# A change to a kernel

A Trainium2 kernel in raw Bass. Each change is traced through the code before it is run; then its result is given, and at the end why.

## The inputs

The reference program's inputs, by name, type and shape:

~~~text
L0_attn_x: float32 [8, 512, 256]
L0_attn_ln_w: float32 [2, 256]
L0_attn_ln_b: float32 [2, 256]
L0_attn_in_proj_w: float32 [2, 1160, 256]
L0_attn_conv_w: float32 [2, 640, 4]
L0_attn_conv_b: float32 [2, 640]
L0_attn_dt_bias: float32 [2, 8]
L0_attn_A_log: float32 [2, 8]
L0_attn_D: float32 [2, 8]
L0_attn_rms_w: float32 [2, 512]
L0_attn_out_proj_w: float32 [2, 256, 512]
L0_ffn_gate_w: float32 [256, 8]
L0_ffn_gate_b: float32 [8]
L0_ffn_w1: float32 [8, 256, 2048]
L0_ffn_b1: float32 [8, 2048]
L0_ffn_w2: float32 [8, 1024, 256]
L0_ffn_b2: float32 [8, 256]
~~~

## The kernel

This version passes the check below. Parts that the changes do not touch are left out, as marked.

~~~python
from contextlib import ExitStack
import concourse.bass as bass
from concourse import mybir
F32 = mybir.dt.float32
F16 = mybir.dt.float16
I32 = mybir.dt.int32
U32 = mybir.dt.uint32
ALU = mybir.AluOpType
ACT = mybir.ActivationFunctionType
AX = mybir.AxisListType
P = 128
NB, T, D = 8, 512, 256
NK = T // P
KD = D // P
NH, HD, DS = 8, 64, 64
DI = NH * HD
NCT = DI // P
NC = NCT + 1
TAPS = 4
# ... lines 20 to 25 stand in the diff
NTILE = NTOK // P
W1N, W2N = KD * 2 * FF, NF * D
WEX = W1N + W2N
S1, S2 = 16.0, 32.0
# ... lines 30 to 34 left out
W_OTHER, W_MORE, E_MIN = D, D + 1, D + 2
WB = 3
NJ = (2 * NTOK) // P + NE - 1
# ... lines 38 to 45 left out
FIRST = ["ln0", "ln1"] + PLAIN[:-3] + ["ln0n", "ln1n", "z3"]
ONLY3 = ["t0", "t1", "lg", "rk"]
LAST_HB = 109
USES = {"a0": -1, "a1": 1, "o0": 2, "a2": 3, "o1": 4, "a3": 5, "o2": 6, "o3": 8}
# ... lines 50 to 55 stand in the diff
    eng.wait_ge(sem, count)
class Chain:
    def __init__(self, eng, sem, per, unit):
        self.eng, self.sem, self.base, self.per, self.n = eng, sem, per * unit, per, 0
    def link(self, ins):
        self.n += 1
        ins.then_inc(self.sem, 1)
        self.eng.wait_ge(self.sem, self.base + self.n)
# ... lines 64 to 69 left out
class Step:
    def __init__(self, u, half, layer, parity, fills, half_base, first=False, last=False, s3=False):
        self.u, self.h, self.layer, self.q = u, half, layer, parity
        self.fills, self.hb = fills, half_base
        self.first, self.last, self.s3 = first, last, s3
        self.epilogue = isinstance(u, int) and u >= MAMBA_UNITS
        self.next_layer = 1 if (layer == 1 or (isinstance(u, int) and u == NB - 1)) else 0
    def fill(self, name):
        p = self.fills.index(name)
        return p % 2, self.hb + p // 2
# ... lines 80 to 84 left out
        self.kq, self.n = k % 2, NK * self.u + self.k
        self.layer = st.next_layer if ahead else st.layer
        self.u6, self.st = (NCOUNT_Z * self.u), st
# ... lines 88 to 97 left out
    body(Step(0, 0, 0, 0, PLAIN, 7, first=True))
# ... lines 99 to 108 left out
    body(Step(15, 7, 1, 1, ONLY3, LAST_HB, last=True, s3=True))
    epilogue(Step(16, 8, 1, 0, ONLY3, LAST_HB + 2, s3=True))
def build(nc, x, w_in, conv_w, conv_b, ln_w, ln_b, dt_bias, a_log, d_skip, rms_w, w_out,
# ... lines 112 to 119 left out
    with ctx:
        def sb(name, shape, dt=F32):
            return ctx.enter_context(nc.sbuf_tensor(name, shape, dt))
        def sem(name):
            return ctx.enter_context(nc.semaphore(name))
        ident = sb("ident", [P, P])
# ... lines 126 to 130 left out
        half_neg = sb("half_neg", [P, NK])
        iota_e = sb("iota_e", [P, NE])
        qbase = sb("qbase", [P, NE])
        route = sb("route", [P, NTILE, 2])
        count = sb("count", [P, NE])
        last_count = sb("last_count", [P, NB])
# ... lines 137 to 144 left out
        def carver():
            at = [0]
            def carve(*shape, dt=F32, peek=False):
                n = 1
                for s in shape:
                    n *= s
                if dt is F16:
                    n //= 2
                ap = arena[:, at[0]:at[0] + n]
                assert at[0] + n <= ARENA, at[0] + n
                if not peek:
                    at[0] += n
                if dt is not F32:
                    ap = ap.bitcast(dt)
                if len(shape) == 2:
                    ap = ap.rearrange("p (a b) -> p a b", a=shape[0])
                elif len(shape) == 3:
                    ap = ap.rearrange("p (a b c) -> p a b c", a=shape[0], b=shape[1])
                elif len(shape) == 4:
                    ap = ap.rearrange("p (a b c d) -> p a b c d", a=shape[0], b=shape[1], c=shape[2])
                return ap
            return carve
        carve = carver()
# ... lines 168 to 174 stand in the diff
        cw, cb = carve(2, NC, TAPS), carve(2, NC)
        lnw, lnb = carve(MAMBA_UNITS + 1, KD), carve(MAMBA_UNITS + 1, KD)
        rmsw = carve(2, NCT)
        dtb, aneg, dsk = carve(2, NH), carve(2, NH), carve(2, NH)
        gw, gb = carve(KD, NE), carve(NE)
        hres = carve(2, NK, D)
        bT, cT = carve(2, T), carve(2, T)
        zs = carve(2, NK, DI)
        step_t, step_b = carve(2, P), carve(NK, NH * P)
# ... lines 184 to 189 left out
        y1, y2 = carve(2, NH, HD), carve(2, NH, HD)
        state, state_d = carve(2, NH, HD), carve(NH, HD)
        gT = carve(2, 2, NCT, P, dt=F16)
# ... lines 193 to 215 stand in the diff
        b1a, b1v = carve(NE, 2 * NF), carve(NE, NF)
# ... lines 217 to 226 left out
        nt, end = carve(NE), carve(NE)
# ... lines 228 to 235 left out
        total = carve(NTILE, D)
# ... lines 237 to 241 left out
        pa = [ctx.enter_context(nc.psum_tensor(f"pa{i}", [P, T], F32)) for i in range(2)]
        pe_ = [ctx.enter_context(nc.psum_tensor(f"pe{i}", [P, T], F32)) for i in range(2)]
        pt = ctx.enter_context(nc.psum_tensor("pt", [P, T], F32))
# ... lines 245 to 251 stand in the diff
        params = sem("params")
        prepared = sem("prepared")
        hln_in = [sem("hln_in0"), sem("hln_in1")]
        hres_in = [sem("hres_in0"), sem("hres_in1")]
# ... lines 256 to 259 left out
        a_free = [sem("a_free0"), sem("a_free1")]
        sp_in = sem("sp_in")
# ... lines 262 to 268 left out
        out_full, out_free = sem("out_full"), sem("out_free")
# ... lines 270 to 272 left out
        scan_done = sem("scan_done")
        wdt_ready = sem("wdt_ready")
# ... lines 275 to 283 left out
        g_ready = sem("g_ready")
# ... lines 285 to 291 stand in the diff
        r_var, r_rs, x1_ready = sem("r_var"), sem("r_rs"), sem("x1_ready")
        gap_ready, p2_ready = sem("gap_ready"), sem("p2_ready")
        oh_ready = sem("oh_ready")
        slot_ready = sem("slot_ready")
        scattered = [sem("scattered0"), sem("scattered1")]
        c_dve1, c_dve2, c_dve3 = sem("c_dve1"), sem("c_dve2"), sem("c_dve3")
        c_act, c_prep, c_pool = sem("c_act"), sem("c_prep"), sem("c_pool")
# ... lines 299 to 306 left out
        bias_ready = sem("bias_ready")
# ... lines 308 to 314 stand in the diff
        f_t_full, f_t_free = sem("f_t_full"), sem("f_t_free")
# ... lines 316 to 341 left out
        def _(sp):
# ... lines 343 to 380 left out
            sp.wait_ge(consts, N_CONSTS)
            for s in range(2):
                row = DUMMY + (2 + s) * P
                sp.dma_start(queue[row:row + P, :], zeros[:, :]).then_inc(stored[s], 16)
            def store_steps(v):
                sp.wait_ge(ex_ready, v + 1)
                sp.dma_start(step_rows[v % 2], step_t[0:NK * NH, v % 2]).then_inc(step_out, 16)
# ... lines 388 to 394 stand in the diff
            for k in range(NK):
                spread_steps(0, k)
# ... lines 397 to 408 stand in the diff
                    spread_steps(u + 1, 0)
                if 1 <= u <= NB:
                    sp.wait_ge(hx_ready, u)
                    sp.dma_start(rows(hx, u - 1), hres[:, 1 - q]).then_inc(hx_out[1 - q], 16)
                if 2 <= u < 2 + CLEAR_STEPS:
                    a, b = NTILE + (u - 2) * CLEAR, NTILE + (u - 1) * CLEAR
                    sp.dma_start(answer[a * P:b * P, :].rearrange("(j p) d -> p j d", p=P),
                                 zeros[:, 0:D].unsqueeze(1).to_broadcast([P, CLEAR, D])).then_inc(cleared, 16)
                if u > NB:
                    b = u - 1 - NB
                    sp.wait_ge(x1_ready, b + 1)
                    sp.dma_start(x1_rows[b * T:(b + 1) * T, :].rearrange("(k p) d -> p k d", p=P),
                                 x1b[:, 1 - q, :, 0:D]).then_inc(stored[1 - q], 16)
# ... lines 422 to 427 left out
            for e in range(NE):
                end_e = sp.value_load(plan_i[0:1, 3 * NJT + e:3 * NJT + e + 1], min_val=0, max_val=NTOK)
                sp.dma_start(queue[bass.ds(end_e + e * QROWS, P), :], zeros[:, :]).then_inc(padded, 16)
# ... lines 431 to 442 left out
            with sp.Fori(0, NJ // WB) as i:
                for r in range(WB):
# ... lines 445 to 449 left out
                    sp.dma_start(answer[bass.ds((WB * i + r) * P, P), :], yt[:, r]).then_inc(ans_out[r], 16)
            for b in range(NB):
                sp.wait_ge(f_out, b + 1)
                sp.dma_start(out[b * T:(b + 1) * T, :].rearrange("(k p) d -> p k d", p=P),
                             total[:, b * NK:(b + 1) * NK]).then_inc(out_done, 16)
            sp.wait_ge(out_done, 16 * NB)
        @block.tensor
        def _(pe):
            def fill(st, name, product):
                bank, before = st.fill(name)
                at_least(pe, a_free[bank], before)
                product(pa[bank]).then_inc(a_full[bank], 1)
            def s1_fill(st, name):
                l, vq = st.next_layer, 1 - st.q
                v = st.u + 1
                passes = [(d, ab) for d in range(KD) for ab in PASSES]
                if name[:2] == "ln":
                    d, ahead = int(name[2]), not (st.u == -1 and len(name) == 3) if isinstance(st.u, int) else True
                    w, wq = (st.u + 2, st.q) if ahead else (0, 0)
                    if d == 0:
                        pe.wait_ge(ln_done, w + 1)
                    def go(bank):
                        for k in range(NK):
# ... lines 473 to 480 stand in the diff
                    def go(bank):
                        for k in range(NK):
                            for n, (d, (a, b)) in enumerate(passes):
                                ins = pe.matmul(bank[:, k * NH:(k + 1) * NH], uT[:, vq, a, d, k * P:(k + 1) * P],
# ... lines 485 to 501 left out
            def s3_fill(st, name):
# ... lines 503 to 511 left out
                elif name == "lg":
                    for n in ("t0", "t1"):
                        bank, before = st.fill(n)
# ... lines 515 to 592 left out
            def chunk_d(c):
                pe.wait_ge(pt_free, c.use("o") + 1)
                at_least(pe, out_free, c.n)
                if not c.st.last:
                    if c.k == 0:
                        pe.wait_ge(ex_ready, c.u + 2)
                    elif c.k == 1:
                        pe.wait_ge(bs_ready, c.u + 2)
                elif c.k == 0:
                    pe.wait_ge(bs_ready, c.u + 1)
                passes = [(t, ab) for t in range(NCT) for ab in PASSES]
                for n, (t, (a, b)) in enumerate(passes):
                    ins = pe.matmul(OUT, gT[:, c.kq, a, t, :], wout[:, c.layer, b, t, :],
                                    start=(n == 0), stop=(n == len(passes) - 1))
                ins.then_inc(out_full, 1)
# ... lines 608 to 686 left out
            def epilogue(st):
                do_fills(st, ["t0"])
                do_fills(st, ["t1"])
# ... lines 690 to 697 stand in the diff
            def experts(i):
                v = pe.value_load(plan_i[0:1, bass.ds(i + 2 * NJT, 1)], min_val=0, max_val=1023)
# ... lines 700 to 741 left out
            ex_, _ = experts(0)
# ... lines 743 to 746 left out
            with pe.Fori(1, NJ // WB) as i:
                ex_, before = experts(i)
# ... lines 749 to 754 left out
            _, before = experts(NJ // WB)
            result(NJ // WB - 1, WB - 1, before)
        @block.scalar
        def _(act_e):
            e = act_e
            def wait_fill(st, name):
                bank, before = st.fill(name)
                e.wait_ge(a_full[bank], before + 1)
                return bank, before
            def ln_out(st, name):
                bank, _ = wait_fill(st, name)
# ... lines 766 to 775 stand in the diff
                bank, _ = wait_fill(st, c)
                at_least(e, xc_done, m - 1)
                ct = int(c[1])
                e.activation(acc[:, mq], pa[bank][:, :], ACT.Identity, scale=cw[:, l, ct, TAPS - 1:TAPS],
                             bias=cb[:, l, ct:ct + 1]).then_inc(acc_init, 1)
            def conv_silu(st, c):
                idx, ct, vq = CONV_ORDER.index(c), int(c[1]), 1 - st.q
                mq = (1 - st.q + idx) % 2
                bank, before = st.fill(c)
                e.wait_ge(a_free[bank], before + 1)
# ... lines 786 to 791 left out
            def z_silu(st, k):
                bank, _ = wait_fill(st, f"z{k}")
                e.activation(zs[:, 1 - st.q, k, :], pa[bank][:, :], ACT.Silu, scale=1.0 / S1).then_inc(a_free[bank], 1)
            def softplus(st):
# ... lines 796 to 802 stand in the diff
                v, vq = st.u + 1, 1 - st.q
                e.wait_ge(cs_full, v + 1)
                at_least(e, step_out, 16 * (v - 1))
                e.activation(step_t[0:NK * NH, vq, 1:P], STEP[:, 1:P], ACT.Exp)
                e.activation(ex[:, vq].rearrange("p s n -> p (s n)"), CS, ACT.Exp).then_inc(ex_ready, 1)
            def b_rows(st):
                e.wait_ge(btr_full, st.u + 2)
                e.activation(bs[:, 1 - st.q].rearrange("p k n -> p (k n)"), BTR, ACT.Copy).then_inc(bs_ready, 1)
            def chunk_a(c):
                n, kq = c.n, c.kq
                e.wait_ge(pt_full, c.use("a") + 1)
                at_least(e, xd_ready, n - 1)
                e.activation(xs[:, kq].rearrange("p h d -> p (h d)"), pt[:, :], ACT.Copy).then_inc(pt_free, 1)
            def chunk_c(c):
                kq = c.kq
                e.wait_ge(pt_full, c.use("o") + 1)
                e.activation(gT[:, kq, 0].rearrange("p c t -> p (c t)"), pt[:, :], ACT.Copy, scale=SG).then_inc(gh_ready, 1)
            def squares(c):
# ... lines 821 to 833 stand in the diff
            def ln_apply(w, wq):
                e.wait_ge(ln_rs, w + 1)
                for k in range(NK):
                    ins = e.activation(hln[:, wq, k, :], hln[:, wq, k, :], ACT.Identity, scale=rs[:, k:k + 1],
                                       bias=nb[:, k:k + 1])
                ins.then_inc(ln_done, 1)
            def x1_apply(st):
                wq = 1 - st.q
                e.wait_ge(r_rs, st.u - NB)
                before = st.h - 1 if wq == 1 else st.h
                e.wait_ge(stored[wq], 16 * before + 16)
                e.wait_ge(scattered[wq], 128 * (before - 4) + 16)
                e.sem_inc(hop, 1)
                for k in range(NK):
                    ins = e.activation(x1b[:, wq, k, 0:D], ob[:, wq, k, :], ACT.Identity, scale=rrs[:, k:k + 1],
                                       bias=rnb[:, k:k + 1])
                ins.then_inc(x1_ready, 1)
            def first_state(c):
                e.wait_ge(z_full, c.u6 + 1)
                e.activation(state[0:DS, 0].rearrange("p h d -> p (h d)"), pz[0:DS, :], ACT.Copy).then_inc(z_free, 1)
            def gap_tanh(st):
                e.wait_ge(gap_ready, st.u - NB)
# ... lines 856 to 862 left out
            def body(st):
# ... lines 864 to 878 left out
# ... lines 879 to 885 stand in the diff
# ... lines 886 to 891 left out
# ... lines 892 to 898 stand in the diff
# ... lines 899 to 904 left out
# ... lines 905 to 911 stand in the diff
# ... lines 912 to 918 left out
# ... lines 919 to 925 stand in the diff
# ... lines 926 to 1018 left out
        def _(dve):
            def ln_stats(w, hw, wq):
                ch = Chain(dve, c_dve1, 2, w)
# ... lines 1022 to 1032 left out
                dve.tensor_scalar(ve, mv[:, :, 1], EPS, None, ALU.add).then_inc(ln_var, 1)
            def wait_fill(st, name):
                bank, before = st.fill(name)
                dve.wait_ge(a_full[bank], before + 1)
                return bank, before
            def g_low(c):
                dve.wait_ge(gh_ready, c.n + 1)
                dve.scalar_tensor_tensor(gT[:, c.kq, 1].rearrange("p c t -> p (c t)"), pt[:, :], SG,
                                         gT[:, c.kq, 0].rearrange("p c t -> p (c t)"), ALU.mult,
                                         ALU.subtract).then_inc(pt_free, 1)
            def dt_first(st):
                l, v = st.next_layer, st.u + 1
                bank, _ = wait_fill(st, "dt")
                src = pa[bank][:, 0:NK * NH].rearrange("p (k h) -> p k h", k=NK)
                ins = dve.scalar_tensor_tensor(dtr, src, 1.0 / S1, dtb[:, l].unsqueeze(1).to_broadcast([P, NK, NH]),
# ... lines 1048 to 1059 stand in the diff
                m, mq = 5 * (st.u + 1) + idx, (1 - st.q + idx) % 2
                bank, _ = st.fill(c)
                dve.wait_ge(acc_init, m + 1)
                for s in range(1, TAPS):
                    ins = dve.scalar_tensor_tensor(acc[:, mq, s:T], pa[bank][:, 0:T - s],
                                                   cw[:, l, ct, TAPS - 1 - s:TAPS - s], acc[:, mq, s:T],
                                                   ALU.mult, ALU.add)
# ... lines 1067 to 1097 stand in the diff
                                  ALU.mult).then_inc(m_done, 1)
# ... lines 1099 to 1103 left out
            def chunk_b2(c):
                n, k, kq = c.n, c.k, c.kq
# ... lines 1106 to 1115 left out
            def next_state(c):
                k, kq = c.k, c.kq
                dve.wait_ge(z_full, c.u6 + 2 * k + 1)
                dve.wait_ge(sd_ready, 2 * c.u + k)
                dve.tensor_tensor(state[0:DS, kq], pz[0:DS].rearrange("p (h d) -> p h d", h=NH), state_d[0:DS],
                                  ALU.add).then_inc(z_free, 1)
# ... lines 1122 to 1128 stand in the diff
                dve.sem_inc(hop, 1)
                for k in range(NK):
                    ins = dve.bn_aggr(rmv[:, k, :], rst6[:, k, :])
# ... lines 1132 to 1134 left out
                dve.tensor_scalar(rve, rmv[:, :, 1], EPS, None, ALU.add).then_inc(r_var, 1)
                return ch
            def s3_top(st, ch):
                bank, before = wait_fill(st, "lg")
                src = pa[bank][:, 0:NK * NE].rearrange("p (k e) -> p k e", k=NK)
                dve.tensor_tensor(logit, src, gb.unsqueeze(1).to_broadcast([P, NK, NE]), ALU.add).then_inc(a_free[bank], 1)
                dve.wait_ge(a_free[bank], before + 1)
                dve.sem_inc(hop, 1)
                for k in range(NK):
                    ins = dve.max(top8[:, k, :], logit[:, k, :])
                ch.link(ins)
                dve.sem_inc(hop, 1)
# ... lines 1147 to 1161 stand in the diff
                wq = 1 - st.q
# ... lines 1163 to 1186 stand in the diff
                s1, s3 = not st.last, st.s3
                c = [Chunk(st, k) for k in range(NK + 1)]
# ... lines 1189 to 1196 stand in the diff
                chunk_b2(c[0])
                if st.first:
                    low_weights(1, late_w)
                if s1:
                    taps(st, "c0", ch1)
# ... lines 1202 to 1207 stand in the diff
                chunk_b1(c[1])
# ... lines 1209 to 1214 left out
                if s1 and s3:
# ... lines 1216 to 1221 stand in the diff
# ... lines 1222 to 1225 left out
                chunk_b2(c[2])
# ... lines 1227 to 1232 stand in the diff
                    s3_top(st, ch3)
                chunk_b2(c[3])
                if s1:
                    scan(c[4])
# ... lines 1237 to 1244 stand in the diff
                    ins = dve.scalar_tensor_tensor(w_split[:, 0, 1, a:b], w_raw[:, a:b], scale, w_split[:, 0, 0, a:b],
                                                   ALU.mult, ALU.subtract)
                if n == 3:
# ... lines 1248 to 1253 stand in the diff
                taps(st, "c4", ch1)
# ... lines 1255 to 1258 left out
                taps(st, "c3", ch1)
# ... lines 1260 to 1267 stand in the diff
                low_parts(2)
                s3_top(st, ch3)
                low_parts(3)
                s3_place(st, ch3)
            S1_LINKS = 1 + NC * (TAPS - 2)
            dve.wait_ge(consts, N_CONSTS)
            ln_stats(0, 0, 0)
            dve.wait_ge(params, 16 * N_PARAMS)
            dve.tensor_scalar(cw, cw, 1.0 / S1, None, ALU.mult)
            dve.tensor_scalar(rmsw, rmsw, S2 / SG, None, ALU.mult).then_inc(c_prep, 1)
            dve.wait_ge(c_prep, 2)
            dve.tensor_scalar(aneg, aneg, -1.0, None, ALU.mult)
# ... lines 1280 to 1283 left out
            def low_weights(l, done):
# ... lines 1285 to 1287 left out
                dve.tensor_tensor(wout[:, l, 1], wout_raw[l], wout[:, l, 0], ALU.subtract).then_inc(done, 1)
# ... lines 1289 to 1455 left out
        def _(pool):
# ... lines 1457 to 1494 left out
            def first_weights():
                for s in range(2):
                    pool.wait_ge(a_free[s], LAST_HB)
                load_weights(0)
            def split(e):
                p = e % 2
                for n in range(4):
                    for a, b, scale in quarter(n):
# ... lines 1503 to 1505 left out
                        ins = pool.tensor_tensor(low, raw, high, ALU.subtract)
                next_(ins)
                pool.sem_inc(w_have, 1)
# ... lines 1509 to 1532 stand in the diff
                at_least(pool, x1_ready, st.u - (NB + 1))
                link(pool.tensor_tensor(rrs, rve, half_neg[:, :], ALU.pow), r_pow, st.u - (NB + 1))
                pool.tensor_tensor(rnb, rnm, rrs, ALU.mult).then_inc(r_rs, 1)
            def scatter(m, mq, first, end_):
                if first == 0:
                    pool.wait_ge(slot_ready, m + 1)
                    pool.sem_inc(hop, 1)
                for n in range(first, end_):
                    pool.indirect_dma_start(queue, bass.IndirectOffsetOnAxis(ap=slot[:, mq, n:n + 1], axis=0),
                                            x1b[:, mq, n % NK, :], None).then_inc(scattered[mq], 16)
# ... lines 1543 to 1545 left out
            def x_dt(c):
                q, n, k, kq = c.q, c.n, c.k, c.kq
                pool.wait_ge(pt_free, c.use("a") + 1)
                at_least(pool, y_full, n - 1)
                pool.tensor_tensor(dtx[:, kq], xs[:, kq], by_head(dt_s[:, q, k]), ALU.mult).then_inc(dtx_ready, 1)
            def x_w(c):
                q, k, kq, u6 = c.q, c.k, c.kq, c.u6
                pool.wait_ge(pt_free, c.use("a") + 1)
                pool.wait_ge(wdt_ready, c.u + 1)
                at_least(pool, z_full, (u6 + 1) if k == 2 else (u6 - 1 - 2 * k))
                pool.tensor_tensor(xw[:, kq], xs[:, kq], by_head(wdt[:, q, k]), ALU.mult).then_inc(xw_ready, 1)
            def x_d(c):
                n, kq = c.n, c.kq
                at_least(pool, y_free, n - 1)
                pool.tensor_tensor(xd[:, kq], xs[:, kq], by_head(dsk[:, c.layer]), ALU.mult).then_inc(xd_ready, 1)
# ... lines 1561 to 1565 left out
            def add_xd(c):
                pool.wait_ge(z_free, c.u6 + 2 * c.k)
                pool.wait_ge(xd_ready, c.n + 1)
                pool.tensor_tensor(y1[:, c.kq], y1[:, c.kq], xd[:, c.kq], ALU.add).then_inc(ysum_ready, 1)
            def gated(c):
                n, k, kq = c.n, c.k, c.kq
                pool.wait_ge(y_free, n + 1)
                at_least(pool, ss_ready, n - 1)
                before = {0: -1, 1: 1, 2: 3, 3: 5}[k]
                if isinstance(c.u, int) and c.u == 0 and k < 2:
                    before = 0
                at_least(pool, pt_free, 8 * c.u + before if before or k >= 2 else 0)
                pool.tensor_tensor(g[:, kq], y2[:, kq], zs[:, c.q, k].rearrange("p (h d) -> p h d", h=NH),
# ... lines 1579 to 1589 stand in the diff
                old_state(c[1])
                if not st.first and not st.s3:
# ... lines 1592 to 1594 left out
                    rsqrt_x1(st)
# ... lines 1596 to 1601 stand in the diff
                old_state(c[2])
                add_xd(c[2])
                if not st.last:
                    rsqrt_ln(st.u + 2)
# ... lines 1606 to 1636 stand in the diff
                scatter(NB - 2, 0, 3, 4)
# ... lines 1638 to 1645 left out
            for e in range(1, NE):
                if e == 1:
                    pool.wait_ge(plan_done, 1)
                    for s in range(2):
                        pool.wait_ge(scattered[s], 16 * 2 * NK * (NB // 2) + 16)
                        pool.wait_ge(stored[s], 16 * NB + 16)
# ... lines 1652 to 1725 left out
~~~

## The check

Each version is built for the chip and then run in the instruction-level simulator with its race detector on. The run must end, and the outputs must be finite and agree with the reference within bounds. A version can fail by a data race, a semaphore race, a deadlock, NaN or inf, wrong values, a read of memory that it has not written, or a refusal by the build. The simulator fills memory that was never written with NaN and refuses most reads of bytes that still belong to an earlier tile. The race detector takes semaphore waits and drains, with what follows from them, as order. Queue order serves between TensorE's matmuls and transposes, except in the row-tile case below; on another engine it does not order a compute instruction's write after an earlier compute instruction's read, whatever the distance. It also counts as data races, when nothing orders them, two engines on one PSUM bank and 32-partition quadrant, reads included; two matmuls from different row tiles of one tiling mode into one bank and quadrant; and two Pool instructions in which different Q7 cores both read or both write the same 16 partitions, the cores being counted from each operand's start partition. A wait on an engine's compute instruction covers its earlier compute instructions. Most reads of SBUF or PSUM bytes last written under another tensor's name are refused, padding included.

## Change 1, to the kernel above

~~~diff
--- before.py
+++ after.py
@@ -20,6 +20,7 @@
 DPROJ = 2 * DI + 2 * DS + NH
 OX, OBC, ODT = DI, 2 * DI, 2 * DI + 2 * DS
 EPS = 1e-5
+DT_CAP = 20.0
 NE, FF = 8, 1024
 NF = FF // P
 NTOK = NB * T
@@ -50,6 +51,7 @@
 CONV_ORDER = ["c4", "c0", "c1", "c2", "c3"]
 MAMBA_UNITS = 2 * NB
 NCOUNT_Z = 2 * (NK - 1)
+SCANS = NH // 2
 def at_least(eng, sem, count):
     if isinstance(count, int) and count <= 0:
         return
@@ -168,7 +170,6 @@
         win = carve(2, 2, KD, DPROJ, dt=F16)
         hln = carve(2, NK, D)
         uT = carve(2, 2, KD, T, dt=F16)
-        uf = carve(KD, T)
         acc = carve(2, T)
         xcT = carve(2, NCT, T)
         wout = carve(2, 2, NCT, D, dt=F16)
@@ -193,23 +194,20 @@
         junk = carve(DI)
         wout_raw.append(carve(NCT, D, peek=True))
         x1T = carve(KD, T)
-        st6, mv, ve, rs, nm, nb = carve(NK, 6), carve(NK, 2), carve(NK), carve(NK), carve(NK), carve(NK)
-        rst6, rmv, rve, rrs, rnm, rnb = carve(NK, 6), carve(NK, 2), carve(NK), carve(NK), carve(NK), carve(NK)
-        ss, sve, srs = carve(2, NK), carve(NK), carve(NK)
-        dtr, nab, e1, l1 = carve(NK, NH), carve(NK, NH), carve(NK, NH), carve(NK, NH)
+        st6, ve, rs, nm, nb = carve(NK, 6), carve(NK), carve(NK), carve(NK), carve(NK)
+        rst6, rve, rrs, rnm, rnb = carve(NK, 6), carve(NK), carve(NK), carve(NK), carve(NK)
+        ss, sve, srs = carve(2, NK), carve(2, NK), carve(2, NK)
+        capped, e1, l1 = carve(NK, NH), carve(NK, NH), carve(NK, NH)
         dt_s, a_s = carve(2, NK, NH), carve(2, NK, NH)
         logit, top8 = carve(NK, NE), carve(NK, 8)
-        top_i, top_f = carve(NK, 8, dt=U32), carve(NK, 8)
+        top_i = carve(NK, 8, dt=U32)
         gap, p2 = carve(NK), carve(NK)
-        oh1, oh2, oh = carve(NK, NE), carve(NK, NE), carve(NK, NE)
-        pos, pick, base = carve(NK, NE), carve(2, NK, NE), carve(NK, NE)
-        pw = carve(NK, 2)
+        oh, base, pos = carve(NK, NE), carve(NK, NE), carve(NK, NE)
         slot = carve(2, 2 * NK, dt=U32)
         win_raw = carve(2, KD, DPROJ, peek=True)
         g = carve(2, NH, HD)
         ob = carve(2, NK, D)
         x1b = carve(2, NK, QW)
-        sgn, e_gt = carve(NK), carve(NK)
         carve = carver()
         w_raw = carve(WEX)
         w_split = carve(2, 2, WEX, dt=F16)
@@ -245,7 +243,24 @@
         pm = ctx.enter_context(nc.psum_tensor("pm", [P, T], F32))
         py = ctx.enter_context(nc.psum_tensor("py", [P, T], F32))
         pz = ctx.enter_context(nc.psum_tensor("pz", [P, T], F32))
-        CBT, IDENT4 = pe_[0][:, 0:P], pe_[1]
+        CBT, IDENT2 = pe_[0][:, 0:P], pe_[1][:, 0:2 * P]
+        at_small = [2 * P]
+        def small(*shape):
+            n = 1
+            for d in shape:
+                n *= d
+            ap = pe_[1][:, at_small[0]:at_small[0] + n]
+            at_small[0] += n
+            assert at_small[0] <= T
+            if len(shape) == 2:
+                ap = ap.rearrange("p (a b) -> p a b", a=shape[0])
+            elif len(shape) == 3:
+                ap = ap.rearrange("p (a b c) -> p a b c", a=shape[0], b=shape[1])
+            return ap
+        mv, rmv = small(NK, 2), small(NK, 2)
+        dtr, dt_p = small(NK, NH), small(NK, NH)
+        top_v, top_f, pair, picked = small(NK), small(NK, 2), small(NK, 2, NE), small(NK, 2, NE)
+        pw, sgn, e_gt, more = small(NK, 2), small(NK), small(NK), small(NK)
         CS, STEP, BTR = pm[:, 0:3 * NK * NH], pm[0:NK * NH, P:2 * P], pm[:, 0:NK * DS]
         OUT = pm[:, T - D:T]
         consts = sem("consts")
@@ -285,7 +300,6 @@
         ss_ready = sem("ss_ready")
         sve_ready, srs_ready = sem("sve_ready"), sem("srs_ready")
         ln_pow, r_pow = sem("ln_pow"), sem("r_pow")
-        h_ready = sem("h_ready")
         stored = [sem("stored0"), sem("stored1")]
         hx_ready = sem("hx_ready")
         hx_out = [sem("hx_out0"), sem("hx_out1")]
@@ -308,7 +322,7 @@
         glu_done = [sem("glu_done0"), sem("glu_done1")]
         hi_done = [sem("hi_done0"), sem("hi_done1")]
         high_w = sem("high_w")
-        uf_ready, ul_ready = sem("uf_ready"), sem("ul_ready")
+        u_scaled, uh_ready = sem("u_scaled"), sem("uh_ready")
         gh_ready = sem("gh_ready")
         late_w = sem("late_w")
         xq_in = [sem(f"xq_in{i}") for i in range(WB)]
@@ -388,7 +402,7 @@
                 sp.wait_ge(step_out, 16 * (v + 1))
             def spread_steps(v, k):
                 if v > 0:
-                    sp.wait_ge(scan_done, 2 * (NK * (v - 1) + k + 1))
+                    sp.wait_ge(scan_done, SCANS * (NK * (v - 1) + k + 1))
                 sp.dma_start(step_b[:, k], step_rows[v % 2, k * NH:(k + 1) * NH].rearrange("h t -> (h t)").unsqueeze(0)
                              .to_broadcast([P, NH * P])).then_inc(step_in[k], 16)
             store_steps(0)
@@ -397,12 +411,12 @@
             for u in range(MAMBA_UNITS + 1):
                 q = u % 2
                 if u < MAMBA_UNITS:
-                    at_least(sp, h_ready, u - 1)
+                    at_least(sp, out_free, NK * (u - 1))
                     if u >= 2:
                         sp.wait_ge(hx_out[q], 16 * (min(u - 2, NB - 2 + q) // 2 + 1))
                     sp.dma_start(hres[:, q], rows(x, u) if u < NB else rows(hx, u - NB)).then_inc(hres_in[q], 16)
                 if 1 <= u <= NB:
-                    sp.wait_ge(h_ready, u)
+                    sp.wait_ge(out_free, NK * u)
                     sp.dma_start(rows(h1, u - 1), ob[:, 1 - q]).then_inc(stored[1 - q], 16)
                 if u + 1 < MAMBA_UNITS:
                     store_steps(u + 1)
@@ -473,8 +487,9 @@
                             ins = pe.transpose(bank[:, k * P:(k + 1) * P], hln[:, wq, k, d * P:(d + 1) * P], ident[:, :])
                         return ins
                 elif name == "dt":
-                    pe.wait_ge(ul_ready, KD * (v + 1))
                     if isinstance(v, int) and v == 0:
+                        bank, before = st.fill("ln1")
+                        pe.wait_ge(a_free[bank], before + 1)
                         pe.wait_ge(prepared, 1)
                     if isinstance(v, int) and v == NB:
                         pe.wait_ge(late_w, 1)
@@ -690,8 +705,8 @@
                 do_fills(st, ["lg"])
                 do_fills(st, ["rk"])
             pe.wait_ge(consts, N_CONSTS)
-            for n in range(T // P):
-                pe.transpose(IDENT4[:, n * P:(n + 1) * P], ident[:, :], ident[:, :])
+            for n in range(2):
+                pe.transpose(IDENT2[:, n * P:(n + 1) * P], ident[:, :], ident[:, :])
             schedule(pe, body, prologue, epilogue)
             def part(p, hl, first, n):
                 return w_split[:, bass.ds(p, 1), hl, first:first + n].rearrange("p a b -> p (a b)")
@@ -766,10 +781,10 @@
                 d, ahead = int(name[2]), not (st.u == -1 and len(name) == 3) if isinstance(st.u, int) else True
                 w, wq = (st.u + 2, st.q) if ahead else (0, 0)
                 e.sem_inc(hop, 1)
-                for dst in (uT[:, wq, 0, d, :], uf[:, d, :]):
-                    ins = e.activation(dst, pa[bank][:, :], ACT.Identity,
-                                       scale=lnw[:, bass.ds(w, 1), d], bias=lnb[:, bass.ds(w, 1), d])
-                ins.then_inc(a_free[bank], 1)
+                e.activation(pa[bank][:, :], pa[bank][:, :], ACT.Identity, scale=lnw[:, bass.ds(w, 1), d],
+                             bias=lnb[:, bass.ds(w, 1), d]).then_inc(u_scaled, 1)
+                e.wait_ge(u_scaled, KD * w + (d + 1))
+                e.activation(uT[:, wq, 0, d, :], pa[bank][:, :], ACT.Copy).then_inc(uh_ready, 1)
             def conv_first(st, c):
                 idx = CONV_ORDER.index(c)
                 l, m, mq = st.next_layer, 5 * (st.u + 1) + idx, (1 - st.q + idx) % 2
@@ -796,7 +811,7 @@
                 v = st.u + 1
                 e.preload_act_table_set("natural_log_exp_and_others")
                 e.wait_ge(sp_in, v + 1)
-                e.activation(e1, nab, ACT.Exp).then_inc(c_act, 1)
+                e.activation(e1, capped, ACT.Exp).then_inc(c_act, 1)
                 e.wait_ge(c_act, v + 1)
                 e.activation(l1, e1, ACT.Ln, bias=1.0).then_inc(sp_ln, 1)
             def steps(st):
@@ -821,13 +836,8 @@
                 q, n, kq = c.q, c.n, c.kq
                 e.wait_ge(g_ready, n + 1)
                 at_least(e, ss_ready, n)
-                e.activation(junk, g[:, kq].rearrange("p h d -> p (h d)"), ACT.Square, scale=DI ** -0.5,
+                e.activation(junk, g[:, kq].rearrange("p h d -> p (h d)"), ACT.Square, scale=S2 * DI ** -0.5,
                              accum_out=ss[:, q, c.k:c.k + 1]).then_inc(ss_ready, 1)
-            def chunk_d(c):
-                if c.k == 0:
-                    e.wait_ge(stored[c.q], 16 * c.st.h + 16)
-                e.wait_ge(out_full, c.n + 1)
-                e.activation(ob[:, c.q, c.k, :], OUT, ACT.Copy, scale=1.0 / S2).then_inc(out_free, 1)
             def x1_out(st, d):
                 bank, _ = wait_fill(st, f"t{d}")
                 e.activation(x1T[:, d, :], pa[bank][:, :], ACT.Copy).then_inc(a_free[bank], 1)
@@ -879,7 +889,6 @@
                 if s1:
                     conv_silu(st, "c0")
                     conv_first(st, "c1")
-                chunk_d(c[0])
                 if s1:
                     conv_first(st, "c2")
                     conv_silu(st, "c1")
@@ -892,7 +901,6 @@
                 if s1:
                     conv_silu(st, "c2")
                     conv_first(st, "c3")
-                chunk_d(c[1])
                 if s3:
                     x1_out(st, 0)
                     x1_out(st, 1)
@@ -905,7 +913,6 @@
                 if s1:
                     z_silu(st, 1)
                     ln_apply(st.u + 2, st.q)
-                chunk_d(c[2])
                 if s1:
                     z_silu(st, 2)
                 if s3:
@@ -919,7 +926,6 @@
                 if s1:
                     ln_out(st, "ln0")
                     ln_out(st, "ln1")
-                chunk_d(c[3])
                 if s1:
                     z_silu(st, 3)
                 else:
@@ -1048,12 +1054,18 @@
                                                ALU.mult, ALU.add)
                 ins.then_inc(a_free[bank], 1)
                 dve.wait_ge(a_free[bank], st.fill("dt")[1] + 1)
-                dve.scalar_tensor_tensor(nab, dtr, -1.0, dtr, ALU.mult, ALU.min).then_inc(sp_in, 1)
+                dve.tensor_scalar(capped, dtr, DT_CAP, None, ALU.min).then_inc(sp_in, 1)
+            def u_low(w, wq, st, name):
+                (bank, _), d = st.fill(name), int(name[2])
+                dve.wait_ge(uh_ready, KD * w + (d + 1))
+                dve.tensor_tensor(uT[:, wq, 1, d, :], pa[bank][:, :], uT[:, wq, 0, d, :], ALU.subtract
+                                  ).then_inc(a_free[bank], 1)
             def dt_last(st, ch):
                 l, v, vq = st.next_layer, st.u + 1, 1 - st.q
                 dve.wait_ge(sp_ln, v + 1)
-                ch.link(dve.scalar_tensor_tensor(dt_s[:, vq], dtr, 0.0, l1, ALU.max, ALU.add))
-                dve.tensor_tensor(a_s[:, vq], dt_s[:, vq], aneg[:, l].unsqueeze(1).to_broadcast([P, NK, NH]),
+                ch.link(dve.tensor_tensor(dt_p, dtr, l1, ALU.max))
+                dve.tensor_copy(dt_s[:, vq], dt_p)
+                dve.tensor_tensor(a_s[:, vq], dt_p, aneg[:, l].unsqueeze(1).to_broadcast([P, NK, NH]),
                                   ALU.mult).then_inc(a_ready, 1)
             def taps(st, c, ch):
                 idx, ct, l = CONV_ORDER.index(c), int(c[1]), st.next_layer
@@ -1067,31 +1079,30 @@
                     if s < TAPS - 1:
                         ch.link(ins)
                 ins.then_inc(a_free[bank], 1)
-            def end_b(st):
-                wq = 1 - st.q
-                dve.wait_ge(srs_ready, st.u)
-                dve.wait_ge(out_free, NK * st.u)
-                dve.wait_ge(hres_in[wq], 16 * ((st.h + 1) if wq == 0 else st.h))
-                for k in range(NK):
-                    ins = dve.scalar_tensor_tensor(ob[:, wq, k, :], ob[:, wq, k, :], srs[:, k:k + 1],
-                                                   hres[:, wq, k, :], ALU.mult, ALU.add)
-                ins.then_inc(h_ready, 1)
+            def write_out(c):
+                if c.k == 0:
+                    dve.wait_ge(stored[c.q], 16 * c.st.h + 16)
+                    dve.wait_ge(hres_in[c.q], 16 * c.st.h + 16)
+                dve.wait_ge(srs_ready, c.n + 1)
+                dve.wait_ge(out_full, c.n + 1)
+                dve.scalar_tensor_tensor(ob[:, c.q, c.k, :], OUT, srs[:, c.q, c.k:c.k + 1], hres[:, c.q, c.k, :],
+                                         ALU.mult, ALU.add).then_inc(out_free, 1)
             def weigh(st):
                 v, vq = st.u + 1, 1 - st.q
                 dve.wait_ge(ex_ready, v + 1)
                 dve.wait_ge(a_ready, v + 1)
                 dve.tensor_tensor(wdt[:, vq].rearrange("p k h -> p (k h)"), ex[:, vq, 1],
-                                  dt_s[:, vq].rearrange("p k h -> p (k h)"), ALU.mult).then_inc(wdt_ready, 1)
+                                  dt_p.rearrange("p k h -> p (k h)"), ALU.mult).then_inc(wdt_ready, 1)
             def scan(c):
                 dve.wait_ge(step_in[c.k], 16 * (c.u + 1))
                 flat = decay.rearrange("p h t -> p (h t)")
-                for h in range(2):
+                for h in range(0, NH * P, 2 * P):
                     at_least(dve, m_done, c.n)
-                    dve.tensor_tensor_scan(flat[:, h * T:(h + 1) * T], step_b[:, c.k, h * T:(h + 1) * T], IDENT4[:, :],
+                    dve.tensor_tensor_scan(flat[:, h:h + 2 * P], step_b[:, c.k, h:h + 2 * P], IDENT2[:, :],
                                            0.0, ALU.mult, ALU.add).then_inc(scan_done, 1)
             def chunk_mix(c):
                 n, kq = c.n, c.kq
-                dve.wait_ge(scan_done, 2 * n + 2)
+                dve.wait_ge(scan_done, SCANS * (n + 1))
                 dve.wait_ge(cb_full, n + 1)
                 at_least(dve, y_full, n - 1)
                 dve.tensor_tensor(mix[:, kq], decay, CBT.unsqueeze(1).to_broadcast([P, NH, P]),
@@ -1122,7 +1133,7 @@
             def s3_stats(st):
                 ch = Chain(dve, c_dve3, 14, st.u - (NB + 1))
                 wq = 1 - st.q
-                dve.wait_ge(h_ready, st.u)
+                dve.wait_ge(out_free, NK * st.u)
                 for k in range(NK):
                     ins = dve.bn_stats(rst6[:, k, :], ob[:, wq, k, :])
                 ch.link(ins)
@@ -1147,15 +1158,15 @@
                 for k in range(NK):
                     ins = dve.max_index(top_i[:, k, :], top8[:, k, :], logit[:, k, :])
                 ch.link(ins)
-                dve.tensor_tensor(gap, top8[:, :, 1], top8[:, :, 0], ALU.subtract).then_inc(gap_ready, 1)
-                ch.link(dve.tensor_copy(top_f, top_i))
-                iota = iota_e[:, :].unsqueeze(1).to_broadcast([P, NK, NE])
-                dve.tensor_tensor(oh1, iota, top_f[:, :, 0].unsqueeze(2).to_broadcast([P, NK, NE]), ALU.is_equal)
-                ch.link(dve.tensor_tensor(oh2, iota, top_f[:, :, 1].unsqueeze(2).to_broadcast([P, NK, NE]), ALU.is_equal))
-                dve.tensor_tensor(oh, oh1, oh2, ALU.add).then_inc(oh_ready, 1)
+                dve.tensor_copy(top_v, top8[:, :, 0])
+                ch.link(dve.tensor_copy(top_f, top_i[:, :, 0:2]))
+                dve.tensor_tensor(gap, top8[:, :, 1], top_v, ALU.subtract).then_inc(gap_ready, 1)
                 wq = 1 - st.q
-                dve.tensor_tensor(x1b[:, wq, :, E_MIN], top_f[:, :, 0], top_f[:, :, 1], ALU.min)
-                ch.link(dve.tensor_tensor(e_gt, top_f[:, :, 0], top_f[:, :, 1], ALU.is_gt))
+                dve.tensor_reduce(x1b[:, wq, :, E_MIN], top_f, AX.X, ALU.min)
+                ch.link(dve.tensor_tensor(pair, iota_e[:, :].unsqueeze(1).unsqueeze(1).to_broadcast([P, NK, 2, NE]),
+                                          top_f.unsqueeze(3).to_broadcast([P, NK, 2, NE]), ALU.is_equal))
+                dve.tensor_reduce(oh, pair.rearrange("p k s e -> p k e s"), AX.X, ALU.add).then_inc(oh_ready, 1)
+                ch.link(dve.tensor_tensor(e_gt, top_f[:, :, 0], x1b[:, wq, :, E_MIN], ALU.is_gt))
                 ch.link(dve.tensor_scalar(sgn, e_gt, 2.0 / (S1 * S2), -1.0 / (S1 * S2), ALU.mult, ALU.add))
             def s3_place(st, ch):
                 bank, before = wait_fill(st, "rk")
@@ -1163,24 +1174,21 @@
                 rank = pa[bank][:, 0:NK * NE].rearrange("p (k e) -> p k e", k=NK)
                 total = pa[bank][:, NK * NE:2 * NK * NE].rearrange("p (k e) -> p k e", k=NK)
                 dve.wait_ge(p2_ready, st.u - NB)
-                prev = count
-                for k in range(NK):
-                    ins = dve.tensor_tensor(base[:, k, :], prev[:, :] if k == 0 else base[:, k - 1, :], total[:, k, :], ALU.add)
-                    ch.link(ins)
-                dve.tensor_tensor(pos[:, 0, :], rank[:, 0, :], count[:, :], ALU.add)
+                last = last_count[:, bass.ds(st.u - (NB + 1), 1)]
+                for k in range(NK - 1):
+                    ch.link(dve.tensor_tensor(base[:, k, :], count[:, :] if k == 0 else base[:, k - 1, :], total[:, k, :],
+                                              ALU.add))
+                dve.tensor_tensor(last, base[:, NK - 2, NE - 1:NE], total[:, NK - 1, NE - 1:NE], ALU.add)
+                ch.link(dve.tensor_tensor(pos[:, 0, :], rank[:, 0, :], count[:, :], ALU.add))
+                dve.tensor_tensor(count[:, :], base[:, NK - 2, :], total[:, NK - 1, :], ALU.add)
                 dve.tensor_tensor(pos[:, 1:NK, :], rank[:, 1:NK, :], base[:, 0:NK - 1, :], ALU.add).then_inc(a_free[bank], 1)
                 dve.wait_ge(a_free[bank], before + 1)
-                dve.tensor_copy(count[:, :], base[:, NK - 1, :])
-                dve.tensor_tensor(pick[:, 0], pos, oh1, ALU.mult)
-                dve.tensor_tensor(x1b[:, wq, :, W_MORE], p2, sgn, ALU.mult)
-                ch.link(dve.tensor_tensor(pick[:, 1], pos, oh2, ALU.mult))
-                dve.tensor_scalar(x1b[:, wq, :, W_OTHER], x1b[:, wq, :, W_MORE], -0.5, 0.5 / (S1 * S2), ALU.mult, ALU.add)
-                dve.tensor_reduce(pw[:, :, 0], pick[:, 0], AX.X, ALU.add)
-                ch.link(dve.tensor_reduce(pw[:, :, 1], pick[:, 1], AX.X, ALU.add))
-                for s in range(2):
-                    ins = dve.tensor_copy(slot[:, wq, s * NK:(s + 1) * NK], pw[:, :, s])
-                ins.then_inc(slot_ready, 1)
-                dve.tensor_copy(last_count[:, bass.ds(st.u - (NB + 1), 1)], base[:, NK - 1, NE - 1:NE])
+                dve.tensor_tensor(more, p2, sgn, ALU.mult)
+                ch.link(dve.tensor_tensor(picked, pair, pos.unsqueeze(2).to_broadcast([P, NK, 2, NE]), ALU.mult))
+                ch.link(dve.tensor_reduce(pw, picked, AX.X, ALU.add))
+                dve.tensor_copy(x1b[:, wq, :, W_MORE], more)
+                dve.tensor_scalar(x1b[:, wq, :, W_OTHER], more, -0.5, 0.5 / (S1 * S2), ALU.mult, ALU.add)
+                dve.tensor_copy(slot[:, wq].rearrange("p (s k) -> p k s", s=2), pw).then_inc(slot_ready, 1)
                 dve.tensor_copy(route[:, bass.ds(NK * (st.u - (NB + 1)), NK), :], pw)
                 ch.close()
             def body(st):
@@ -1189,8 +1197,6 @@
                 if s1:
                     ch1 = Chain(dve, c_dve2, S1_LINKS, st.u + 1)
                     dt_first(st)
-                if not st.first:
-                    end_b(st)
                 if s1:
                     dt_last(st, ch1)
                     taps(st, "c4", ch1)
@@ -1202,6 +1208,7 @@
                     weigh(st)
                 scan(c[1])
                 g_low(c[0])
+                write_out(c[0])
                 if s3:
                     ch3 = s3_stats(st)
                 chunk_mix(c[1])
@@ -1216,6 +1223,7 @@
                     taps(st, "c2", ch1)
                 scan(c[2])
                 g_low(c[1])
+                write_out(c[1])
                 chunk_mix(c[2])
                 chunk_b1(c[2])
                 if s1:
@@ -1227,6 +1235,7 @@
                 next_state(c[2])
                 scan(c[3])
                 g_low(c[2])
+                write_out(c[2])
                 chunk_mix(c[3])
                 chunk_b1(c[3])
                 if s3:
@@ -1237,8 +1246,11 @@
                 if s3:
                     s3_place(st, ch3)
                 g_low(c[3])
+                write_out(c[3])
                 if s1:
                     chunk_mix(c[4])
+                    u_low(st.u + 2, st.q, st, "ln0")
+                    u_low(st.u + 2, st.q, st, "ln1")
             def low_parts(n):
                 dve.wait_ge(high0, n + 1)
                 for a, b, scale in quarter(n):
@@ -1248,6 +1260,8 @@
                     ins.then_inc(w_have, 1)
             def prologue(st):
                 ch1 = Chain(dve, c_dve2, S1_LINKS, 0)
+                u_low(0, 0, st, "ln0")
+                u_low(0, 0, st, "ln1")
                 dt_first(st)
                 ln_stats(1, 0, 1)
                 dt_last(st, ch1)
@@ -1260,8 +1274,9 @@
                 ch1.close()
                 scan(Chunk(st, NK))
                 chunk_mix(Chunk(st, NK))
+                u_low(1, 1, st, "ln0n")
+                u_low(1, 1, st, "ln1n")
             def epilogue(st):
-                end_b(st)
                 ch3 = s3_stats(st)
                 low_parts(0)
                 low_parts(1)
@@ -1509,24 +1524,21 @@
             def link(ins, done, before):
                 ins.then_inc(done, 1)
                 pool.wait_ge(done, before + 1)
-            def u_low(w, wq, st, name):
-                (bank, before), d = st.fill(name), int(name[2])
-                pool.wait_ge(a_free[bank], before + 1)
-                pool.tensor_tensor(uT[:, wq, 1, d, :], uf[:, d, :], uT[:, wq, 0, d, :], ALU.subtract
-                                   ).then_inc(ul_ready, 1)
             def rsqrt_ln(w):
                 pool.wait_ge(ln_var, w + 1)
                 at_least(pool, ln_done, w)
                 link(pool.tensor_tensor(rs, ve, half_neg[:, :], ALU.pow), ln_pow, w)
                 pool.tensor_tensor(nb, nm, rs, ALU.mult).then_inc(ln_rs, 1)
-            def end(st):
-                pool.wait_ge(ss_ready, 4 * st.u)
+            def spread(c):
+                pool.wait_ge(ss_ready, c.n + 1)
                 pool.sem_inc(hop, 1)
-                link(pool.tensor_scalar(sve, ss[:, 1 - st.q], 1.0, EPS, ALU.mult, ALU.add), sve_ready, st.u - 1)
-                pool.tensor_tensor(srs, sve, half_neg[:, :], ALU.pow).then_inc(srs_ready, 1)
+                link(pool.tensor_scalar(sve[:, c.q, c.k:c.k + 1], ss[:, c.q, c.k:c.k + 1], 1.0, S2 * S2 * EPS, ALU.mult,
+                                        ALU.add), sve_ready, c.n)
+                pool.tensor_tensor(srs[:, c.q, c.k:c.k + 1], sve[:, c.q, c.k:c.k + 1], half_neg[:, 0:1], ALU.pow
+                                   ).then_inc(srs_ready, 1)
             def add_x(st):
                 wq = 1 - st.q
-                pool.wait_ge(h_ready, st.u)
+                pool.wait_ge(out_free, NK * st.u)
                 pool.tensor_tensor(hres[:, wq], ob[:, wq], hres[:, wq], ALU.add).then_inc(hx_ready, 1)
             def rsqrt_x1(st):
                 pool.wait_ge(r_var, st.u - NB)
@@ -1579,11 +1591,10 @@
                                    ALU.mult).then_inc(g_ready, 1)
             def body(st):
                 c = [Chunk(st, k) for k in range(NK + 1)]
-                if not st.first:
-                    end(st)
                 if st.last:
                     first_weights()
                 gated(c[0])
+                spread(c[0])
                 x_dt(c[1])
                 x_w(c[1])
                 x_d(c[1])
@@ -1596,6 +1607,7 @@
                 scatter_before(st, 0, 1)
                 scatter_before(st, 1, 2)
                 gated(c[1])
+                spread(c[1])
                 x_dt(c[2])
                 x_w(c[2])
                 x_d(c[2])
@@ -1606,31 +1618,26 @@
                 scatter_before(st, 2, 3)
                 scatter_before(st, 3, 4)
                 gated(c[2])
+                spread(c[2])
                 x_dt(c[3])
                 x_d(c[3])
                 add_xd(c[3])
                 scatter_before(st, 4, 5)
                 scatter_before(st, 5, 6)
                 gated(c[3])
+                spread(c[3])
                 if not st.last:
                     x_dt(c[4])
                     x_w(c[4])
                     x_d(c[4])
-                    u_low(st.u + 2, st.q, st, "ln0")
-                    u_low(st.u + 2, st.q, st, "ln1")
                 scatter_before(st, 6, 7)
                 scatter_before(st, 7, 8)
             def prologue(st):
-                u_low(0, 0, st, "ln0")
-                u_low(0, 0, st, "ln1")
                 rsqrt_ln(1)
-                u_low(1, 1, st, "ln0n")
-                u_low(1, 1, st, "ln1n")
                 x_dt(Chunk(st, NK))
                 x_w(Chunk(st, NK))
                 x_d(Chunk(st, NK))
             def epilogue(st):
-                end(st)
                 scatter(NB - 2, 0, 0, 1)
                 scatter(NB - 2, 0, 1, 2)
                 scatter(NB - 2, 0, 2, 3)
~~~

### Trace

1. Hunks in order.
 - Constants: adds `DT_CAP` and `SCANS = NH // 2`, which is 4.
 - Arena: `uf`, `nab`, `sgn`, `e_gt` and others go; `sve` becomes (2, NK); `mv`, `rmv`, `dtr`, `top_f`, `pw` leave SBUF.
 - PSUM: `IDENT4` (512 columns of `pe_[1]`) becomes `IDENT2` (256 columns); `small()` places twelve tensors in the other half of that bank.
 - Semaphores: `h_ready`, `uf_ready`, `ul_ready` go; `u_scaled`, `uh_ready` come.
 - SP: waits on `scan_done` scaled by `SCANS`; `h_ready` waits become `out_free`.
 - PE: the `dt` wait changes; two identity transposes instead of four.
 - ACT: `ln_out` scales in place in `pa`; `chunk_d` is removed; `squares` is scaled by S2.
 - DVE: `u_low`, `write_out`, a new softplus, four scans per chunk, rewritten routing; `end_b` is removed.
 - Pool: `u_low` and `end` are removed; `spread` is per chunk.

2. Does `small` fit? mv 8, rmv 8, dtr 32, dt_p 32, top_v 4, top_f 8, pair 64, picked 64, pw 8, sgn 4, e_gt 4, more 4: 240 columns. 256 + 240 = 496, within T = 512. The assert holds, and it is one 2 KiB bank.

3. Does any VectorE instruction get two PSUM tensor inputs? The Trainium skill's PSUM page says the second would read as zeros. `dt_p` takes `dtr` and `l1` (SBUF). `a_s` takes `dt_p` and `aneg`. `weigh` takes `ex` and `dt_p`. `gap` takes `top8` and `top_v`. `e_gt` takes `top_f` and `x1b`. `picked` takes `pair` and `pos`. `more` takes `p2` and `sgn`. The scan takes `step_b` and `IDENT2`; `write_out` takes `OUT` with SBUF `srs` and `hres`; `u_low` takes `pa` and `uT`. One PSUM tensor each. PSUM outputs are fp32, four bytes wide.

4. Does Pool touch a moved tensor? Its printed operands `ve`, `nm`, `rve`, `rnm`, `ss`, `sve`, `srs` stay in the arena. ACT reads `capped`, not `dtr`. In the printed lines, after the identity transposes, only DVE uses `pe_[1]`.

5. Who orders the first DVE access of `pe_[1]` after PE's writes there? PE does
 `pe.wait_ge(consts, N_CONSTS)`, then twice `pe.transpose(IDENT2[:, n * P:(n + 1) * P], ...)`, with no `then_inc`. DVE starts with
 `dve.wait_ge(consts, N_CONSTS)` and `ln_stats(0, 0, 0)`. That function ends with `dve.tensor_scalar(ve, mv[:, :, 1], EPS, None, ALU.add).then_inc(ln_var, 1)`, and `mv` is now `small(NK, 2)`, columns 256 to 263 of `pe_[1]`. Both engines pass the same `consts` wait; PE writes columns 0 to 255 while DVE writes and reads `mv`, on all 128 partitions: the same bank and all four quadrants.

6. Could a wait in the omitted body of `ln_stats` close this? It would have to be on something PE increments after the transposes. After them PE enters `schedule`, whose first LayerNorm fill does `pe.wait_ge(ln_done, w + 1)` with w = 0, so at least 1. `ln_done` comes from ACT's `ln_apply`, after `e.wait_ge(ln_rs, w + 1)`; `ln_rs` comes from Pool's `rsqrt_ln`, after `pool.wait_ge(ln_var, w + 1)`; `ln_var` is incremented by this very last instruction of `ln_stats(0)`. A DVE wait on that fill, placed before `mv`, would thus be a cycle. Other fills come behind this one in PE's program order, and the `dt`, `c` and `z` ones need `uT`, made from the LayerNorm fills. The omitted lines do not change, and formerly `mv` was SBUF with no need of PE. The load of `hln` comes by DMA and says nothing of PE. Nothing printed orders the two.

7. Does disjointness of columns save it? The skill's PSUM page says collisions go by bank and quadrant, whether or not the bytes are the same, and the check counts this as a race. The previous version's first DVE use of `pe_[1]` was in `scan`, after DVE's `dt_first` had waited `a_full`, which PE increments after the transposes. The new `mv` access comes ahead of that.

8. Softplus: `max(dtr, ln(1 + exp(min(dtr, 20))))`. At dtr = 30, l1 is about 20 and 30 is taken; at 0, 0.693; at −5, 0.0067. Values agree. `capped` is rewritten only after DVE's earlier `sp_ln` wait.

9. `u_low`: ACT scales `pa`, waits `u_scaled` at KD·w + d + 1 (1, 2, then 3, 4), writes the high part and increments `uh_ready`; DVE waits the same count and frees the bank. PE's first `dt` waits for `ln1`'s bank explicitly and for `ln0`'s through its own slot, two fills earlier. Later `dt` fills depend on the `PLAIN` order, which is left out, though `FIRST` ends in ln0n, ln1n, z3, where z3 takes ln0n's bank and `dt` ln1n's.

10. `write_out`: for u = 0, k = 0 it waits stored at 16·h + 16, hres_in, `srs_ready` 1 and `out_full` 1. `spread` increments `srs_ready` once per chunk, so n + 1 agrees. SP reloads `hres[q]` at u after `out_free` ≥ 4(u − 1), covering unit u − 2. Pool's `add_x` read of `ob` precedes the `hres_in` that DVE waits for, through `hx_ready` and `hx_out`.
 OUT shares `pm` with CS and BTR, which ACT reads: PE writes OUT of chunk 0 after `ex_ready` u + 2 and of chunk 1 after `bs_ready` u + 2. The PE waits before CS and BTR are left out.

11. Scale: ss carries S2², EPS carries S2², so srs is 1/S2 of the old one, replacing ACT's `scale=1.0 / S2`. Agrees.

12. Chain counts for `s3`: the printed top part has links max, max_index, top_f, pair, e_gt, sgn: 6, as before. The place part has 3 bases, pos, picked, pw: 6, as before (4 + 1 + 1). The base of 14 is kept. `count` is rewritten after the link on `pos[0]`, which reads it.

13. Scans: 8 heads × 128 in steps of 256 give 4 increments per chunk; `chunk_mix` waits 4(n + 1), and `spread_steps` 4(4(v − 1) + k + 1). They match.

14. Weighing: the remaining changes close or rest on unseen lines. The one open fault is at the start of the kernel: `mv` in `pe_[1]` beside PE's unsignalled identity transposes, both released by `consts`. It is independent of later schedule, and the dependency chain from `ln_var` to PE's first fill leaves no room for a hidden PE wait. The forecast is a PSUM bank data race between TensorE and VectorE.

Verdict before the run: it fails with a data race (chance of passing: 6 in 100).

### Result

The version failed with a data race.

~~~text
PsumBankConflict: PSUM bank conflict (core 0): DVE WRITE(pe1) and the earlier PE WRITE(pe1) both use PSUM bank 3, partitions 0-31, and nothing orders them: the earlier instruction is PE instruction #2 and engine DVE is only synchronized with PE instructions through #0.
Prior Instruction I-698 :  PE Matmult out=[dt.float32@pe1_set+128:[[512, 128], [1, 128]]] in=[dt.float32@ident_set:[[128, 128], [1, 128]], dt.float32@ident_set:[[128, 128], [1, 128]]] start_tensor_calc=True stop_tensor_calc=True is_transpose=True tile_size=(128, 128) tile_position=(0, 0) 
Current Instruction I-8334 : DVE BNStatsAggregate out=[dt.float32@pe1_set+256:[[512, 128], [1, 2]]] in=[dt.float32@arena_set+42726:[[50400, 128], [1, 6]]] 
~~~

## Trying a fix

Step 5 found this fault: PE instruction #2 is the second `IDENT2` transpose (`pe1_set+128`), and the DVE BNStatsAggregate at `pe1_set+256` writes `mv` for `ln_stats(0, 0, 0)`. A completion increment on that transpose, awaited before `ln_stats`, orders the bank's first DVE use.

~~~diff
--- before.py
+++ after.py
@@ -324,4 +324,5 @@
         high_w = sem("high_w")
         u_scaled, uh_ready = sem("u_scaled"), sem("uh_ready")
+        ident_ready = sem("ident_ready")
         gh_ready = sem("gh_ready")
         late_w = sem("late_w")
@@ -707,5 +708,6 @@
             pe.wait_ge(consts, N_CONSTS)
             for n in range(2):
-                pe.transpose(IDENT2[:, n * P:(n + 1) * P], ident[:, :], ident[:, :])
+                ins = pe.transpose(IDENT2[:, n * P:(n + 1) * P], ident[:, :], ident[:, :])
+            ins.then_inc(ident_ready, 1)
             schedule(pe, body, prologue, epilogue)
             def part(p, hl, first, n):
@@ -1287,4 +1289,5 @@
             S1_LINKS = 1 + NC * (TAPS - 2)
             dve.wait_ge(consts, N_CONSTS)
+            dve.wait_ge(ident_ready, 1)
             ln_stats(0, 0, 0)
             dve.wait_ge(params, 16 * N_PARAMS)
~~~

The increment sits on the last transpose and covers the first; it needs only `consts`, so DVE's wait closes no cycle. The semaphore is incremented once, and the change removed three while adding two, so it takes a freed place. The remaining risk is a fault hidden until now: DVE frees the LayerNorm banks after `chunk_mix`, and the order of the PE fills there is left out. That keeps the chance moderate. Chance of passing: 72 in 100.

The patched version passed the check.

The run confirms that the increment and wait remove the race, and the check found no further fault; the patched version was not run on a chip. It cures the fault and gives up only the overlap of `ln_stats(0, 0, 0)` with the two transposes. Putting `mv` back in SBUF would also serve, at the cost of part of the change. The forecast's "DVE frees the LayerNorm banks after `chunk_mix`" does not hold for the prologue's `u_low(0, 0, ...)` calls, which come first.

## Why change 1 failed

The deciding rule is the check's, which agrees with the Trainium skill's PSUM page: two engines conflict by bank and 32-partition quadrant, whatever the columns. In the kernel before the change `mv` was in the arena, and DVE reached `IDENT4` only in `scan`, after `dt_first` had waited on an `a_full` that PE raises after its transposes.

On hardware the result could be wrong if the two overlap: the page reports `PSUM_COLLISION`, and a colliding VectorE write mostly dropped. Not run.

The trace in hindsight. The forecast was right, by the reported cause. Step 6 rested partly on the unseen body of `ln_stats`; the message, showing DVE synchronized with PE only through #0, settles that no wait hidden there orders the pair.

Step 9's bank assignment for z3 and `dt` leans on list positions whose `PLAIN` part is left out. Steps 9 and 10 left the later `dt` fills and the CS and BTR waits open; the patched version keeps those lines and passed, so the check found nothing there. Steps 5, 6 and 7 decide the case, and they hold.

To carry over. When a tensor moves from SBUF into spare columns of a PSUM bank, find its first access and check that a semaphore wait, or what follows from one, orders it after every other engine's earlier access to that bank and quadrant, unsignalled setup writes included. Check its later accesses in the same way against any access that another engine makes there.
